# GpSimd gather and scatter of the expert tiles unrolled to a fixed tile count, with index lists read in place and the surplus trips released by VectorE

A Trainium2 kernel in raw Bass, reviewed for correctness before it was run.

## The reference

~~~python
import numpy as np
import jax
import jax.numpy as jnp
def _softmax(x, axis=-1):
    return jax.nn.softmax(x, axis=axis)
def _gelu(x):
    return jax.nn.gelu(x, approximate=True)
def _silu(x):
    return jax.nn.silu(x)
def _sigmoid(x):
    return jax.nn.sigmoid(x)
def _layernorm(x, axis=-1, eps=1e-05):
    m = jnp.mean(x, axis=axis, keepdims=True)
    v = jnp.var(x, axis=axis, keepdims=True)
    return (x - m) / jnp.sqrt(v + eps)
def _scatter_add(tgt, idx, src, axis=0):
    return tgt.at[idx].add(src)
def _segment_sum(src, seg, n):
    return jax.ops.segment_sum(src, seg, n)
kernel_name = 'mk_xattn_ffn_d1_seqx_r8_371e19'
def setup_inputs(seed: int=0):
    np.random.seed(seed)
    _w = jnp.asarray
    def _rec_inputs():
        import jax
        import jax.numpy as jnp
        _rk = jax.random.key(seed)
        x = 7.22e-05 + 1 * jax.random.normal(jax.random.fold_in(_rk, 1), (32, 64, 128), jnp.float32)
        _lenS = 64 - jax.random.randint(jax.random.fold_in(_rk, 7), (32,), 0, max(1, 64 // 4) + 1, jnp.int32)
        _lenS2 = 64 - jax.random.randint(jax.random.fold_in(_rk, 8), (32,), 0, max(1, 64 // 4) + 1, jnp.int32)
        _ctx_1024P = jax.random.normal(jax.random.fold_in(_rk, 11), (32, 16, 128), jnp.float32)
        _ctx_1024c = jax.random.dirichlet(jax.random.fold_in(_rk, 511), 0.3 * jnp.ones((16,), jnp.float32), (32, 64))
        _ctx_1024t = jnp.einsum('bsk,bkd->bsd', _ctx_1024c, _ctx_1024P)
        _ctx_1024t = _ctx_1024t * jax.lax.rsqrt(jnp.mean(jnp.square(_ctx_1024t)) + 1e-12) * 0.953939
        ctx_1024 = 4.13588e-05 + 0.999923 * (_ctx_1024t + 0.3 * jax.random.normal(jax.random.fold_in(_rk, 611), (32, 64, 128), jnp.float32))
        return (x, ctx_1024)
    x, ctx_1024 = _rec_inputs()
    def _L0_xattn_setup():
        import jax, jax.numpy as jnp
        import numpy as np
        R = 3.9
        STRENGTH = 0.1
        N_ITER = 10
        I0 = 1.0
        OMEGA = 1.0
        KWAVE = 2.0
        ALPHA_BASE = 1.0
        LC = 0.5
        DE = 2.0
        CHIRP_N = 1
        AMIN = 0.1
        AMAX = 3.0
        FD = 1.5
        T = 0.0
        ATT_ALPHA = 1.5
        EPS = 1e-10
        FCI = 0.7
        STAB = 0.8
        DEMAND = 0.6
        BASE = 0.5
        SENS = 1.0
        DECAY = 0.1
        B, S, D4 = (4, 256, 128)
        def hamilton(a, b):
            aw, ax, ay, az = jnp.split(a, 4, axis=-1)
            bw, bx, by, bz = jnp.split(b, 4, axis=-1)
            w = aw * bw - ax * bx - ay * by - az * bz
            x = aw * bx + ax * bw + ay * bz - az * by
            y = aw * by - ax * bz + ay * bw + az * bx
            z = aw * bz + ax * by - ay * bx + az * bw
            return jnp.concatenate([w, x, y, z], axis=-1)
        key = jax.random.key(seed)
        ks = jax.random.split(key, 8)
        sc = 0.02
        return {'query': jax.random.normal(ks[0], (B, S, D4), jnp.float32), 'memory': jax.random.normal(ks[1], (B, S, D4), jnp.float32), 'Wq': jax.random.normal(ks[2], (D4, D4), jnp.float32) * sc, 'bq': jnp.zeros((D4,), jnp.float32), 'Wk': jax.random.normal(ks[3], (D4, D4), jnp.float32) * sc, 'bk': jnp.zeros((D4,), jnp.float32), 'Wv': jax.random.normal(ks[4], (D4, D4), jnp.float32) * sc, 'bv': jnp.zeros((D4,), jnp.float32)}
    _L0_xattn_all = _L0_xattn_setup()
    _L0_xattn_in = {k: v for k, v in _L0_xattn_all.items() if k in ('Wq', 'bq', 'Wk', 'bk', 'Wv', 'bv')}
    del _L0_xattn_all
    def _L0_ffn_setup():
        import jax, jax.numpy as jnp
        import numpy as np
        D_MODEL = 128
        NUM_EXPERTS = 8
        TOP_K = 2
        B, S = (1, 256)
        key = jax.random.key(seed)
        ks = jax.random.split(key, 8)
        sd = 1.0 / np.sqrt(D_MODEL)
        x = jax.random.normal(ks[0], (B, S, D_MODEL), dtype=jnp.float32)
        gate_w = jax.random.normal(ks[1], (D_MODEL, NUM_EXPERTS), dtype=jnp.float32) * sd
        gate_b = jnp.zeros((NUM_EXPERTS,), dtype=jnp.float32)
        w1 = jax.random.normal(ks[2], (NUM_EXPERTS, D_MODEL, 8 * D_MODEL), dtype=jnp.float32) * sd
        b1 = jnp.zeros((NUM_EXPERTS, 8 * D_MODEL), dtype=jnp.float32)
        w2 = jax.random.normal(ks[3], (NUM_EXPERTS, 4 * D_MODEL, D_MODEL), dtype=jnp.float32) * (1.0 / np.sqrt(4 * D_MODEL))
        b2 = jnp.zeros((NUM_EXPERTS, D_MODEL), dtype=jnp.float32)
        return {'x': x, 'gate_w': gate_w, 'gate_b': gate_b, 'w1': w1, 'b1': b1, 'w2': w2, 'b2': b2}
    _L0_ffn_all = _L0_ffn_setup()
    _L0_ffn_in = {k: v for k, v in _L0_ffn_all.items() if k in ('gate_w', 'gate_b', 'w1', 'b1', 'w2', 'b2')}
    del _L0_ffn_all
    return {'x': x, 'ctx_1024': ctx_1024, 'L0_xattn_Wq': _L0_xattn_in['Wq'], 'L0_xattn_bq': _L0_xattn_in['bq'], 'L0_xattn_Wk': _L0_xattn_in['Wk'], 'L0_xattn_bk': _L0_xattn_in['bk'], 'L0_xattn_Wv': _L0_xattn_in['Wv'], 'L0_xattn_bv': _L0_xattn_in['bv'], 'L0_ffn_gate_w': _L0_ffn_in['gate_w'], 'L0_ffn_gate_b': _L0_ffn_in['gate_b'], 'L0_ffn_w1': _L0_ffn_in['w1'], 'L0_ffn_b1': _L0_ffn_in['b1'], 'L0_ffn_w2': _L0_ffn_in['w2'], 'L0_ffn_b2': _L0_ffn_in['b2']}
def reference(x, ctx_1024, L0_xattn_Wq, L0_xattn_bq, L0_xattn_Wk, L0_xattn_bk, L0_xattn_Wv, L0_xattn_bv, L0_ffn_gate_w, L0_ffn_gate_b, L0_ffn_w1, L0_ffn_b1, L0_ffn_w2, L0_ffn_b2):
    import jax
    import jax.numpy as jnp
    def _L0_xattn_ref(query, memory, Wq, bq, Wk, bk, Wv, bv):
        import jax, jax.numpy as jnp
        import numpy as np
        R = 3.9
        STRENGTH = 0.1
        N_ITER = 10
        I0 = 1.0
        OMEGA = 1.0
        KWAVE = 2.0
        ALPHA_BASE = 1.0
        LC = 0.5
        DE = 2.0
        CHIRP_N = 1
        AMIN = 0.1
        AMAX = 3.0
        FD = 1.5
        T = 0.0
        ATT_ALPHA = 1.5
        EPS = 1e-10
        FCI = 0.7
        STAB = 0.8
        DEMAND = 0.6
        BASE = 0.5
        SENS = 1.0
        DECAY = 0.1
        B, S, D4 = (4, 256, 128)
        def hamilton(a, b):
            aw, ax, ay, az = jnp.split(a, 4, axis=-1)
            bw, bx, by, bz = jnp.split(b, 4, axis=-1)
            w = aw * bw - ax * bx - ay * by - az * bz
            x = aw * bx + ax * bw + ay * bz - az * by
            y = aw * by - ax * bz + ay * bw + az * bx
            z = aw * bz + ax * by - ay * bx + az * bw
            return jnp.concatenate([w, x, y, z], axis=-1)
        s = jax.nn.sigmoid(jnp.linalg.norm(query, axis=-1))
        for _ in range(N_ITER):
            s = R * s * (1.0 - s)
        q = query * (1.0 + STRENGTH * (s[..., None] - 0.5))
        seq = q.shape[1]
        alpha = float(np.clip(ALPHA_BASE * (1.0 + LC * (FD - DE) / DE), AMIN, AMAX))
        beta = 2 * CHIRP_N + 1 - 2 * FD
        lam = jnp.arange(seq, dtype=q.dtype) / seq
        wave = I0 * jnp.sin(OMEGA * T + alpha * lam) * jnp.cos(OMEGA * T - KWAVE * lam + beta * lam ** 2)
        q = q * (1.0 + 0.1 * wave[None, :, None])
        dop = (1 - DECAY) * BASE + DECAY * jax.nn.sigmoid(jnp.float32(FCI * SENS))
        ser = (1 - DECAY) * BASE + DECAY * jax.nn.sigmoid(jnp.float32(STAB * SENS))
        nor = (1 - DECAY) * BASE + DECAY * jax.nn.sigmoid(jnp.float32(DEMAND * SENS))
        mem = memory * (0.4 * dop + 0.3 * ser + 0.3 * nor)
        Q = q @ Wq.T + bq
        K = mem @ Wk.T + bk
        V = mem @ Wv.T + bv
        Qf = jnp.fft.fft(Q, axis=-2)
        Kf = jnp.fft.fft(K, axis=-2)
        Vf = jnp.fft.fft(V, axis=-2)
        kidx = jnp.arange(seq, dtype=jnp.float32)
        filt = jnp.exp(1j * ATT_ALPHA * jnp.arctan(jnp.log(kidx + EPS)))[None, :, None]
        QK = hamilton(Qf * filt, Kf * filt)
        QKV = hamilton(QK, Vf * filt)
        attended = jnp.fft.ifft(QKV, axis=-2).real.astype(query.dtype)
        return attended
    def _L0_ffn_ref(x, gate_w, gate_b, w1, b1, w2, b2):
        import jax, jax.numpy as jnp
        import numpy as np
        D_MODEL = 128
        NUM_EXPERTS = 8
        TOP_K = 2
        B, S = (1, 256)
        gate_logits = jnp.einsum('bsd,de->bse', x, gate_w) + gate_b
        weights, indices = jax.lax.top_k(gate_logits, TOP_K)
        weights = jax.nn.softmax(weights, axis=-1)
        h = jnp.einsum('bsd,edh->ebsh', x, w1) + b1[:, None, None, :]
        xh, gh = jnp.split(h, 2, axis=-1)
        act = jax.nn.silu(gh) * xh
        out_e = jnp.einsum('ebsf,efd->ebsd', act, w2) + b2[:, None, None, :]
        out_e = jnp.transpose(out_e, (1, 2, 0, 3))
        sel = jnp.take_along_axis(out_e, indices[..., None], axis=2)
        return jnp.sum(sel * weights[..., None], axis=2)
    x = x + _L0_xattn_ref(_layernorm(x, axis=-1), ctx_1024, L0_xattn_Wq, L0_xattn_bq, L0_xattn_Wk, L0_xattn_bk, L0_xattn_Wv, L0_xattn_bv)
    x = x + _L0_ffn_ref(_layernorm(x, axis=-1), L0_ffn_gate_w, L0_ffn_gate_b, L0_ffn_w1, L0_ffn_b1, L0_ffn_w2, L0_ffn_b2)
    return x
_drawn_inputs = setup_inputs
def setup_inputs(seed=0):
    import zlib
    import numpy as np
    out = dict(_drawn_inputs(seed))
    spreads = {'L0_xattn_bq': (0.0, 0.1),
     'L0_xattn_bk': (0.0, 0.1),
     'L0_xattn_bv': (0.0, 0.1),
     'L0_ffn_gate_b': (0.0, 0.8),
     'L0_ffn_b1': (0.0, 0.8),
     'L0_ffn_b2': (0.0, 2.0)}
    factors = {'L0_ffn_gate_w': 3.343, 'L0_ffn_w1': 2.751, 'L0_ffn_w2': 2.906}
    for name, (base, spread) in spreads.items():
        noise = np.random.default_rng([zlib.crc32(name.encode()), seed]).standard_normal(out[name].shape)
        drawn = base * np.exp(spread * noise) if base else spread * noise
        out[name] = jnp.asarray(drawn.astype(out[name].dtype))
    for name, factor in factors.items():
        out[name] = (out[name] * factor).astype(out[name].dtype)
    return out
~~~

## The kernel before

This version passed the check below.

Parts that the change does not touch are left out, as marked.

~~~python
from contextlib import ExitStack
import numpy as np
import concourse.bass as bass
from concourse import mybir
F32 = mybir.dt.float32
F32R = mybir.dt.float32r
BF16 = mybir.dt.bfloat16
I32 = mybir.dt.int32
ALU = mybir.AluOpType
ACT = mybir.ActivationFunctionType
AX = mybir.AxisListType.X
P = 128
BATCH, SEQ, D = 32, 64, 128
TOK = BATCH * SEQ
NT = TOK // P
G = NT // 2
SLOTS = SEQ // 2
E = 8
FF = 512
FC = FF // P
CH = 2
XT = 256
MAX_TILES = (CH * TOK - E) // XT + E
HALVES = XT // P
AHEAD = 3
NCOL = HALVES * (MAX_TILES + AHEAD)
HOT_STARTS = (0, NT // 4, NT // 2, NT - NT // 4, NT - NT // 8)
HOT_PARTS = tuple(zip(HOT_STARTS, HOT_STARTS[1:] + (NT,)))
QUAD = D // 4
TURNS = (range(0, 4), range(4, 8), range(8, 12), range(12, 14), range(14, NT))
NEG = -3.0e38
LN_EPS = 1e-5
BACK = ((0, 3), (3, 8), (8, 13), (13, NT))
LOGISTIC_R, LOGISTIC_N = 3.9, 10
_W = [("ident", 128), ("fwd", 2 * 128), ("alt", 2 * 2), ("wave", 1), ("dc", 3 * 128),
      ("inv", 2 * 3 * 128), ("tri", 128), ("ones", 128), ("iota", 128), ("pcol", CH),
      ("rev", E), ("steps", E), ("reset", E * NT), ("dummy", NCOL)]
COL, _at = {}, 0
# ... lines 39 to 41 left out
NCONST = _at
NFIRST = COL["inv"][0]
FROM_RE = {(0, 0, 0): (0, 1), (0, 0, 1): (2, 1), (1, 0, 0): (2, -1), (1, 0, 1): (0, 1),
           (0, 1, 0): (1, 1), (0, 1, 1): (3, 1), (1, 1, 0): (3, 1), (1, 1, 1): (1, -1)}
FROM_IM = {(0, 0, 0): (1, -1), (0, 0, 1): (3, -1), (1, 0, 0): (3, -1), (1, 0, 1): (1, 1),
           (0, 1, 0): (0, 1), (0, 1, 1): (2, 1), (1, 1, 0): (2, -1), (1, 1, 1): (0, 1)}
def constants():
# ... lines 49 to 68 left out
    weight = np.array([cubed[0]] + [cubed[j] + np.conj(cubed[SEQ - j]) for j in range(1, SLOTS)])
    turn = weight[:, None] * np.exp(2j * np.pi * np.outer(k, s) / SEQ) / SEQ / 2
    inv = np.zeros((P, 2, 3, P))
    for b in range(4):
# ... lines 73 to 81 left out
    put("wave", np.tile(1.0 + 0.1 * wave, 2))
# ... lines 83 to 85 left out
    put("iota", np.tile(np.arange(P), (P, 1)))
    put("pcol", np.arange(P)[:, None] + P * np.arange(CH)[None, :])
    put("rev", np.tile(E - np.arange(E), (P, 1)))
    put("steps", np.tile(XT * np.arange(E), (P, 1)))
    reset = np.ones((P, E, NT))
    reset[:, :, 0] = 0
    put("reset", reset)
    put("dummy", CH + CH * TOK + P * np.arange(NCOL)[None, :] + np.arange(P)[:, None])
    dc = np.zeros((P, 3, P))
    for part in range(3):
# ... lines 96 to 102 left out
class Steps:
    def __init__(self, eng, sem):
        self.eng, self.sem, self.n, self.base = eng, sem, 0, 0
    def done(self, ins):
        ins.then_inc(self.sem, 1)
        self.n += 1
    def settle(self):
        self.eng.wait_ge(self.sem, self.base + self.n)
    def enter(self, at, per_body):
        self.start, self.per_body = self.n, per_body
# ... lines 113 to 116 left out
def build(nc, x, ctx_in, wq, bq, wk, bk, wv, bv, gate_w, gate_b, w1, b1, w2, b2, cst, nyq, out, mem_scale):
    xn_dram = nc.dram_tensor("xn_rows", [TOK, D], F32, kind="Internal").ap()
    y_rows = CH * TOK + P * NCOL
    y_dram = nc.dram_tensor("y_rows", [y_rows, D], F32, kind="Internal").ap()
    tiles = lambda ap: ap.rearrange("(t p) d -> p t d", p=P)
    x_t, ctx_t, out_t, xn_t = tiles(x), tiles(ctx_in), tiles(out), tiles(xn_dram)
    with ExitStack() as ctx:
        def sb(name, shape, dt=F32):
            return ctx.enter_context(nc.sbuf_tensor(name, shape, dt))
        def sem(name):
            return ctx.enter_context(nc.semaphore(name))
# ... lines 128 to 149 left out
        w2_sb = sb("w2_sb", [P, E * FC, D])
        pair_in = lambda ap: ap.rearrange("p (e t) d -> p e (t d)", e=2)
        w1_pair = [pair_in(x1_sb[:]), w1_spare[:], pair_in(x_sb), pair_in(q_sb)]
        b1_rows = sb("b1_rows", [E * 2 * FC, P])
        b2_sb = sb("b2_sb", [P, E, D])
        b1_col = sb("b1_col", [P, E * 2 * FC])
        stats = sb("stats", [P, NT, 6])
        tok = sb("tok", [P, 16, NT])
        spec = sb("spec", [P, 2, 2, 2, P])
        spec_n = sb("spec_n", [P, 2, BATCH])
        q_basis = sb("q_basis", [P, 2, 256])
        prod1 = sb("prod1", [P, 4, 256])
        half1 = sb("half1", [P, 4, 128])
        prod2 = sb("prod2", [P, 4, 256])
        half2 = sb("half2", [P, 4, 128])
        mat = sb("mat", [P, 2, 2, 64])
        mat2 = sb("mat2", [P, 2, 2, 64])
        sums = sb("sums", [P, 2, 14 * QUAD])
        q_n = sb("q_n", [BATCH, 128])
        prod_n = sb("prod_n", [BATCH, 2, 256])
        half_n = sb("half_n", [BATCH, 2, 128])
        mat_n = sb("mat_n", [BATCH, 2, 64])
        sums_n = sb("sums_n", [P, 2, 64])
        logit = sb("logit", [P, NT, E])
        logit2 = sb("logit2", [P, NT, E])
        rt = sums[:].rearrange("p a b -> p (a b)")[:, 0:6 * NT * E].rearrange("p (n t e) -> p n t e", n=6, e=E)
        hot = sb("hot", [P, CH, NT, E])
        chosen = sb("chosen", [P, E, NT])
        ranks = sb("ranks", [P, E, NT])
        slot_e = sb("slot_e", [P, E, NT])
        ex = sb("ex", [P, 10, E])
        ex2 = sb("ex2", [P, E, E])
        rowsum = sb("rowsum", [P, E], BF16)
        tri_b = sb("tri_b", [P, P], BF16)
        ones_b = sb("ones_b", [P, P], BF16)
        bounds = sb("bounds", [P, E], I32)
        slot = sb("slot", [P, CH * NT])
        slot_i = sb("slot_i", [P, 3, CH * NT], I32)
        slot_f = sb("slot_f", [P, 2, CH * NT], BF16)
        iota_b = sb("iota_b", [P, P], BF16)
        hot_lo = shared_a[:].bitcast(BF16).rearrange("p (n q) -> p n q", q=P)
        hot_hi = basis[:].rearrange("p s m d -> p (s m d)")[:, 0:CH * NT * NCOL // 2].bitcast(BF16).rearrange(
            "p (n c) -> p n c", c=NCOL)
        hot_val = shared_b[:].bitcast(BF16).rearrange("p (n a c) -> p n a c", a=2, c=NCOL)
        by_choice = lambda ap: ap.rearrange("p (j t) a c -> p j t a c", j=CH)
        row = sb("row", [P, 6, NCOL])
        lists_all = sb("lists_all", [P, MAX_TILES + 2 * AHEAD, 2, HALVES], I32)
        taken, taken_a = sb("taken", [1, 2]), sb("taken_a", [1, 1])
        lists_now = sb("lists_now", [P, 2, 2, HALVES], I32)
        xg, y_sb = spec[:, 0], spec[:, 1]
        xT_hi = sb("xT_hi", [P, XT], F32R)
        xT_lo = sb("xT_lo", [P, XT], F32R)
        act, silu = prod1, prod2
        x_now = sb("x_now", [P, HALVES, D])
        y_in = xq[:].rearrange("p j t d -> p (j t) d").rearrange("p (t j) d -> p t j d", j=CH)
        x1T = res = ctx_sb
        x1T_bank = lambda t: t // 4 if t < NT - 2 else 0
        bank = ctx.enter_context(nc.psum_tensor("bank", [P, 8, 512], F32))
        def C(name, rows=P):
            return const[0:rows, COL[name][0]:COL[name][1]]
        def sums_from(m2, s):
            n0 = m2[:, 0].rearrange("p q (c d) -> p q c d", d=QUAD)
            n1 = m2[:, 1].rearrange("p q (c d) -> p q c d", d=QUAD)
            add = s.rearrange("p (q r d) -> p q r d", q=2, d=QUAD)[:, :, 0:5:4]
            sub = s[:, 3 * QUAD:9 * QUAD].rearrange("p (q r d) -> p q r d", q=2, d=QUAD)[:, :, 0:3:2]
            return (add, n0[:, :, ::-1], n1), (sub, n0[:, ::-1, ::-1], n1[:, ::-1])
        const_in, rest_in, ctx_in_s, w_in, small_in = (sem(n) for n in ("const_in", "rest_in", "ctx_in", "w_in", "small_in"))
        x_in = [sem(f"x_in{c}") for c in range(2)]
        bias_in, b1_in, w1_hi_ready, w1_ready = (sem(n) for n in ("bias_in", "b1_in", "w1_hi_ready", "w1_ready"))
        w1_in = [sem(f"w1_in{i}") for i in range(4)]
        ident_ready, bias_split, warm_ready, w1_first_hi = (sem(n) for n in ("ident_ready", "bias_split", "warm_ready", "w1_first_hi"))
        w2_in, nyq_in, padded = sem("w2_in"), sem("nyq_in"), sem("padded")
        w_turned, basis_ready, parts_ready, bias_ready, b1_turned, b1_ready = (
            sem(n) for n in ("w_turned", "basis_ready", "parts_ready", "bias_ready", "b1_turned", "b1_ready"))
        v_step, p_step, a_step = sem("v_step"), sem("p_step"), sem("a_step")
        var_ready, sd_ready, norm_ready, exp_ready, scale_ready = (
            sem(n) for n in ("var_ready", "sd_ready", "norm_ready", "exp_ready", "scale_ready"))
        q_ready, nyq_dft, nyq_spec, nyq_proj, nyq_q, nyq_sums = (
            sem(n) for n in ("q_ready", "nyq_dft", "nyq_spec", "nyq_proj", "nyq_q", "nyq_sums"))
        q_basis_ready, last_sums = sem("q_basis_ready"), sem("last_sums")
        dft_done, spec_ready, qk_done, v_done, prod1_ready, half1_ready, prod2_ready, half2_ready, sums_ready, att_done, x1_ready = (
            sem(n) for n in ("dft_done", "spec_ready", "qk_done", "v_done", "prod1_ready", "half1_ready", "prod2_ready",
                             "half2_ready", "sums_ready", "att_done", "x1_ready"))
        var2_ready, sd2_ready, scale2_ready, xn_ready, xn_out, x1_turned, x1T_ready, gate_done = (
            sem(n) for n in ("var2_ready", "sd2_ready", "scale2_ready", "xn_ready", "xn_out", "x1_turned",
                             "x1T_ready", "gate_done"))
        gap_ready, gap_exp, rowsum_ready, counted, bounds_ready, hot_hi_ready, hot_p_ready, hot_c_ready, hots_ready, listed, rows_ready = (
            sem(n) for n in ("gap_ready", "gap_exp", "rowsum_ready", "counted", "bounds_ready", "hot_hi_ready", "hot_p_ready", "hot_c_ready", "hots_ready",
                             "listed", "rows_ready"))
        gathered = [[sem(f"gathered{par}{h}") for h in range(HALVES)] for par in range(2)]
        scattered = [[sem(f"scattered{par}{h}") for h in range(HALVES)] for par in range(2)]
        x_moved, xT_turned, xT_hi_ready, xT_ready, up_done, silu_ready, act_ready, down_done, y_ready = (
            sem(n) for n in ("x_moved", "xT_turned", "xT_hi_ready", "xT_ready", "up_done", "silu_ready", "act_ready", "down_done", "y_ready"))
        lists_taken = sem("lists_taken")
        y_in_s = [sem(f"y_in{c}") for c in range(4)]
        p_ready, second_ready, res_ready, out_done = (sem(n) for n in ("p_ready", "second_ready", "res_ready", "out_done"))
        block = ctx.enter_context(nc.Block())
        @block.sync
        def _(sp):
            for c in range(2):
                sp.dma_start(x_sb[:, 8 * c:8 * c + 8, :], x_t[:, 8 * c:8 * c + 8, :]).then_inc(x_in[c], 16)
            sp.dma_start(ctx_sb[:], ctx_t).then_inc(ctx_in_s, 16)
            sp.wait_ge(x_in[1], 16)
            sp.dma_start(w1_pair[0], w1[0:2].rearrange("e d h -> d e h")).then_inc(w1_in[0], 16)
            sp.dma_start(const[:, NFIRST:], cst[:, NFIRST:]).then_inc(rest_in, 16)
            sp.wait_ge(padded, 3)
            sp.dma_start(nyq_inv[0:BATCH, :], nyq).then_inc(nyq_in, 16)
            def load_w1(i):
                sp.dma_start(w1_pair[i], w1[2 * i:2 * i + 2].rearrange("e d h -> d e h")).then_inc(w1_in[i], 16)
            load_w1(1)
            sp.dma_start(b2_sb[:].rearrange("p e d -> p (e d)"),
                         b2.rearrange("e d -> (e d)").partition_broadcast(P)).then_inc(small_in, 16)
            sp.dma_start(w2_sb[:], w2.rearrange("e (c f) d -> f (e c) d", f=P)).then_inc(w2_in, 16)
            sp.wait_ge(x1_ready, G)
            load_w1(2)
            for c in range(4):
                sp.wait_ge(xn_ready, 4 * (c + 1))
                sp.dma_start(xn_t[:, 4 * c:4 * c + 4, :], q_sb[:, 4 * c:4 * c + 4, :]).then_inc(xn_out, 16)
            sp.wait_ge(xn_out, 64)
            load_w1(3)
            sp.wait_ge(bounds_ready, 1)
            last = sp.value_load(bounds[0:1, E - 1:E], min_val=E, max_val=MAX_TILES)
            for h in range(HALVES):
                sp.wait_ge(scattered[0][h], ((last + 1) // 2) * 16 + 16)
                sp.wait_ge(scattered[1][h], (last // 2) * 16 + 32)
            sp.wait_ge(w1_ready, E)
            y_back = y_dram[0:CH * TOK].rearrange("(p t j) d -> p t j d", t=NT, j=CH)
            for c, (first, end) in enumerate(BACK):
                sp.dma_start(y_in[:, first:end], y_back[:, first:end]).then_inc(y_in_s[c], 16)
            for c, (first, end) in enumerate(BACK):
                sp.wait_ge(res_ready, c + 1)
                sp.dma_start(out_t[:, first:end, :], res[:, first:end, :]).then_inc(out_done, 16)
            sp.wait_ge(out_done, 64)
        @block.scalar
        def _(a):
            a.dma_start(const[:, 0:NFIRST], cst[:, 0:NFIRST]).then_inc(const_in, 16)
            for i, w in enumerate((wq, wk, wv)):
                a.dma_start(w_raw[:, i, :], w).then_inc(w_in, 16)
            for i, b in enumerate((bq, bk, bv)):
                a.dma_start(bias_col[:, i:i + 1], b.unsqueeze(1)).then_inc(bias_in, 16)
            a.dma_start(b1_rows[:], b1.rearrange("e (c f) -> (e c) f", f=P)).then_inc(b1_in, 16)
# ... lines 291 to 294 left out
            nc.scalar.activation(tok[:, 6, :], tok[:, 1, :], ACT.Sqrt, scale=float(D)).then_inc(sd_ready, 1)
            nc.scalar.activation(taken_a[:], tok[0:1, 2, 0:1], ACT.Exp)
            a.wait_ge(norm_ready, 1)
            nc.scalar.activation(tok[:, 7, :], tok[:, 5, :], ACT.Exp, scale=-1.0).then_inc(exp_ready, 1)
# ... lines 299 to 343 left out
            keep_q(G - 1, 1)
            nc.scalar.activation(taken_a[:], C("pcol", 1)[:, 0:1], ACT.Sqrt)
            def keep_x1T(n, tiles):
                a.wait_ge(x1_turned, n)
# ... lines 348 to 360 left out
            for j in range(CH):
                n = slice(j * NT, (j + 1) * NT)
                a.wait_ge(hot_hi_ready, j + 1)
                nc.scalar.activation(hot_val[:, n, 0, :], hot_hi[:, n], ACT.Copy, scale=C("pcol")[:, j:j + 1]).then_inc(hot_p_ready, 1)
            for t in range(NT):
                nc.scalar.activation(by_choice(hot_val)[:, :, t, 1, :], hot_hi.rearrange("p (j t) c -> p j t c", j=CH)[:, :, t, :],
                                     ACT.Copy, scale=float(t + 1)).then_inc(hot_c_ready, 1)
            for e in range(4, E):
                high_part(e)
            nc.scalar.activation(taken_a[:], C("pcol", 1)[:, 0:1], ACT.Silu)
            def keep_xT_hi(n):
                a.wait_ge(xT_turned, n + 1)
                nc.scalar.activation(xT_hi[:], bank[:, 4, 0:XT], ACT.Copy).then_inc(xT_hi_ready, 1)
            a.wait_ge(bounds_ready, 1)
            ends = [a.value_load(bounds[0:1, e:e + 1], min_val=e + 1, max_val=MAX_TILES) for e in range(E)]
            keep_xT_hi(0)
            a.wait_ge(b1_ready, 1)
            for e in range(E):
                with a.Fori(ends[e - 1] if e else 0, ends[e]) as t:
                    for c in range(FC):
                        a.wait_ge(up_done, FC * t + c + 1)
# ... lines 382 to 391 left out
        def _(v):
# ... lines 393 to 398 left out
            def ln_moments(part):
# ... lines 400 to 403 left out
                st.settle()
                st.done(ts(tok[:, 0, part], tok[:, 0, part], 0.5, None, ALU.mult))
                st.done(tt(tok[:, 1, part], tok[:, 1, part], tok[:, 1, part], ALU.mult))
                op(stt, tok[:, 1, part], tok[:, 1, part], D / 4.0, tok[:, 2, part], ALU.mult, ALU.add)
                st.settle()
                st.done(ts(tok[:, 2, part], tok[:, 1, part], 1.0 / D, LN_EPS, ALU.mult, ALU.add))
                return ts(tok[:, 1, part], tok[:, 1, part], 1.0 / D, None, ALU.mult)
            def ln_rstd(part):
                st.done(nc.vector.reciprocal(tok[:, 4, part], tok[:, 3, part]))
# ... lines 413 to 435 left out
            v.wait_ge(exp_ready, 1)
            op(ts, tok[:, 8, :], tok[:, 7, :], 1.0, None, ALU.add)
            op(nc.vector.reciprocal, tok[:, 8, :], tok[:, 8, :])
            op(ts, tok[:, 7, :], tok[:, 8, :], -1.0, 1.0, ALU.mult, ALU.add)
# ... lines 440 to 448 left out
            for (r, ri, c), (part, sign) in FROM_RE.items():
                at = r * 128 + ri * 64 + c * QUAD
                ts(bbasis[0:9, at:at + QUAD], parts[:, part * QUAD:(part + 1) * QUAD], float(sign), None,
                   ALU.mult).then_inc(bias_ready, 1)
            def low_part(e):
# ... lines 454 to 478 left out
            def residual(g, par):
                v.wait_ge(att_done, g + 1)
                pair = bass.ds(2 * g, 2)
                tt(x1_sb[:, pair, :], x_sb[:, pair, :], bank[:, 6 + par, 0:256].rearrange("p (t d) -> p t d", t=2),
                   ALU.add).then_inc(x1_ready, 1)
            def residual_stats(g):
                v.wait_ge(x1_ready, g + 1)
                for j in range(2):
                    st.done(nc.vector.bn_stats(stats[:, bass.ds(2 * g + j, 1), :], x1_sb[:, bass.ds(2 * g + j, 1), :]))
            def add_halves(prod, half):
                st.done(tt(half[:], prod[:, :, 0:128], prod[:, :, 128:256], ALU.add))
            def stage(g, par, residuals, beside=None):
                qk = bank[:, 2 + par, :].rearrange("p (s n) -> p s n", s=2)
                left = q_basis[:, par, :].rearrange("p (n d) -> p n d", n=4)
# ... lines 493 to 546 left out
            ln_moments(every).then_inc(var2_ready, 1)
            by_tile_e = lambda ap: ap.rearrange("p (t e) -> p t e", e=E)
            over_e = lambda ap: ap.unsqueeze(2).to_broadcast([P, NT, E])
            over_t = lambda ap: ap.unsqueeze(1).to_broadcast([P, NT, E])
            rev = over_t(C("rev"))
            v.wait_ge(gate_done, NT + 1)
# ... lines 553 to 571 left out
            st.settle()
            by_e = lambda ap: ap.rearrange("p t e -> p e t")
            st.done(tt(chosen[:], by_e(hot[:, 0]), by_e(hot[:, 1]), ALU.add))
            tt(tok[:, 12, :], tok[:, 15, :], tok[:, 11, :], ALU.subtract).then_inc(gap_ready, 1)
# ... lines 576 to 583 left out
            op(nc.vector.tensor_reduce, ex[:, 1, :], ex2[:], AX, ALU.add)
            op(ts, ex[:, 1, :], ex[:, 1, :], 1.0, None, ALU.max)
            op(nc.vector.tensor_tensor_scan, ex[:, 2, :], C("ones")[:, 0:E], ex[:, 1, :], 0.0, ALU.mult, ALU.add)
            op(tt, ex[:, 3, :], ex[:, 2, :], ex[:, 1, :], ALU.subtract)
            cp(bounds[:], ex[:, 2, :]).then_inc(bounds_ready, 1)
            op(stt, ex[:, 4, :], ex[:, 3, :], float(XT), bank[:, 3, 0:E], ALU.mult, ALU.add)
            op(tt, slot_e[:], ranks[:], chosen[:], ALU.subtract)
# ... lines 591 to 598 left out
            st.settle()
            st.done(ts(slot_i[:, 1, :], slot_i[:, 0, :], 7, None, ALU.logical_shift_right))
            st.done(ts(slot_i[:, 2, :], slot_i[:, 0, :], P - 1, None, ALU.bitwise_and))
            op(cp, slot_f[:], slot_i[:, 1:3, :])
            st.settle()
# ... lines 604 to 609 left out
            for first, end in HOT_PARTS:
                shape_lo = [P, CH, end - first, P]
                tt(hot_lo.rearrange("p (j t) q -> p j t q", j=CH)[:, :, first:end],
                   iota_b[:].unsqueeze(1).unsqueeze(1).to_broadcast(shape_lo),
                   slot_lo[:, :, first:end].unsqueeze(3).to_broadcast(shape_lo), ALU.is_equal).then_inc(hots_ready, 1)
            by_tile = lambda ap: ap.rearrange("p (t h) -> p t h", h=HALVES)
            v.wait_ge(listed, 1)
            op(cp, row[:, 5, :], bank[:, 7, 0:NCOL])
# ... lines 618 to 622 left out
            st.settle()
            ts(lists_all[:, 0:MAX_TILES + AHEAD, 0, :], by_tile(row[:, 4, :]), 0.0, None, ALU.max).then_inc(rows_ready, 1)
            op(ts, row[:, 5, :], row[:, 5, :], float(NT), -1.0, ALU.mult, ALU.add)
            op(tt, row[:, 5, :], row[:, 5, :], bank[:, 7, NCOL:2 * NCOL], ALU.add)
            op(stt, row[:, 2, :], row[:, 3, :], (CH * NT - 1.0 / P) / CH, row[:, 5, :], ALU.mult, ALU.add)
            st.settle()
            stt(lists_all[:, AHEAD:, 1, :], by_tile(row[:, 2, :]), float(CH), by_tile(row[:, 1, :]), ALU.mult, ALU.add).then_inc(rows_ready, 1)
            def keep_xT(n):
                v.wait_ge(xT_hi_ready, n + 1)
                tt(xT_lo[:], bank[:, 4, 0:XT], xT_hi[:].bitcast(F32), ALU.subtract).then_inc(xT_ready, 1)
            def move_x(n):
                cp(x_now[:], xg[:, bass.ds(n % 2, 1)].rearrange("p o h d -> p (o h) d")).then_inc(x_moved, 1)
            def end_of(e):
                return v.value_load(bounds[0:1, e:e + 1], min_val=e + 1, max_val=MAX_TILES)
            v.wait_ge(bounds_ready, 1)
            ends = [end_of(0), end_of(1)]
            v.wait_ge(w1_ready, 2)
            for e in range(2, 4):
                low_part(e)
            for h in range(HALVES):
                v.wait_ge(gathered[0][h], 16)
            move_x(0)
            keep_xT(0)
            for h in range(HALVES):
                v.wait_ge(gathered[1][h], 16)
            move_x(1)
            ends.append(end_of(2))
            for e in range(E):
                with v.Fori(ends[e - 1] if e else 0, ends[e]) as t:
                    v.wait_ge(down_done, t + 1)
                    for c in range(FC):
                        v.wait_ge(silu_ready, FC * t + c + 1)
                        stt(act[:, c, :], bank[:, c, 0:XT], b1_col[:, e * 2 * FC + c:e * 2 * FC + c + 1],
                            silu[:, c, :], ALU.add, ALU.mult).then_inc(act_ready, 1)
                    keep_xT(t + 1)
                    v.wait_ge(down_done, t + 2)
                    for h in range(HALVES):
                        v.wait_ge(scattered[0][h], (t // 2) * 16 + 16)
                        v.wait_ge(scattered[1][h], ((t + 1) // 2) * 16 + 16)
                    tt(y_sb[:, bass.ds(t % 2, 1)].rearrange("p o h d -> p (o h) d"), bank[:, 5:7, 0:D],
                       b2_sb[:, e:e + 1, :].to_broadcast([P, HALVES, D]), ALU.add).then_inc(y_ready, 1)
                    for h in range(HALVES):
                        v.wait_ge(gathered[0][h], (t // 2) * 16 + 32)
                        v.wait_ge(gathered[1][h], ((t + 1) // 2) * 16 + 16)
                    move_x(t + 2)
                if e < 4:
                    low_part(e + 4)
                if e + 3 < E:
                    ends.append(end_of(e + 3))
            v.wait_ge(gap_exp, 1)
            op(ts, tok[:, 5, :], tok[:, 13, :], 1.0, None, ALU.add)
            op(nc.vector.reciprocal, tok[:, 6, :], tok[:, 5, :])
            st.settle()
            tt(tok[:, 7, :], tok[:, 13, :], tok[:, 6, :], ALU.mult).then_inc(p_ready, 1)
            st.settle()
            for c, (first, end) in enumerate(BACK):
                v.wait_ge(y_in_s[c], 16)
                for t in range(first, end):
                    st.done(stt(res[:, t, :], y_in[:, t, 0, :], tok[:, 6, t:t + 1], x1_sb[:, t, :], ALU.mult, ALU.add))
                st.settle()
                v.wait_ge(second_ready, end)
                tt(res[:, first:end, :], res[:, first:end, :], y_in[:, first:end, 1, :], ALU.add).then_inc(res_ready, 1)
        @block.gpsimd
        def _(p):
            st = Steps(p, p_step)
            tt = nc.gpsimd.tensor_tensor
            p.wait_ge(bias_in, 48)
            copy = nc.gpsimd.tensor_copy
            def chain(fn, *args):
                if st.n:
                    st.settle()
                st.done(fn(*args))
            chain(copy, bias_part[:, 0:3], bias_col[:])
            chain(tt, bias_rest[:], bias_col[:], bias_part[:, 0:3], ALU.subtract)
            chain(copy, bias_part[:, 3:6], bias_rest[:])
            st.settle()
            tt(bias_part[:, 6:9], bias_rest[:], bias_part[:, 3:6], ALU.subtract).then_inc(bias_split, 1)
            def finish(g, par):
                h = half2[:].rearrange("p (i q) n -> p i q n", i=2)
                p.wait_ge(prod2_ready, g + 1)
                tt(half2[:], prod2[:, :, 0:128], prod2[:, :, 128:256], ALU.add).then_inc(half2_ready, 1)
                p.wait_ge(half2_ready, g + 1)
                st.done(tt(mat2[:, :, 0, :], h[:, :, 0, 0:64], h[:, :, 1, 64:128], ALU.subtract))
                st.done(tt(mat2[:, :, 1, :], h[:, :, 0, 64:128], h[:, :, 1, 0:64], ALU.add))
                st.settle()
                if g >= 2:
                    p.wait_ge(att_done, g - 1)
                (o, n0, n1), (o2, m0, m1) = sums_from(mat2, sums[:, par])
                st.done(tt(o, n0, n1, ALU.add))
                tt(o2, m0, m1, ALU.subtract).then_inc(sums_ready, 1)
                st.settle()
            for g in range(G - 1):
                finish(g, g % 2)
            for n, (par, h) in enumerate((par, h) for par, h in ((0, 0), (0, 1), (1, 0), (1, 1), (1, 0), (1, 1))):
                at = CH * TOK + P * HALVES * MAX_TILES + 32 * n
                p.dma_start(y_dram[at:at + 32], const[0:32, 0:D]).then_inc(scattered[par][h], 16)
            p.wait_ge(bounds_ready, 1)
            last = p.value_load(bounds[0:1, E - 1:E], min_val=E, max_val=MAX_TILES)
            p.wait_ge(rows_ready, 1)
            def take_waits(cell):
                tt(taken[:, cell:cell + 1], C("pcol", 1)[:, 0:1], C("pcol", 1)[:, 0:1], ALU.add)
            def gather(par, offsets):
                for h in range(HALVES):
                    nc.gpsimd.indirect_dma_start(
                        out=xg[:, par, h, :], out_offset=None, in_=xn_dram,
                        in_offset=bass.IndirectOffsetOnAxis(ap=offsets[:, h:h + 1], axis=0)).then_inc(gathered[par][h], 16)
            def take_lists(t, par, pair):
                p.wait_ge(x_moved, t + 2)
                for h in range(HALVES):
                    p.wait_ge(scattered[par][h], 16 * pair + 16 * (1 + par))
                nc.gpsimd.tensor_copy(lists_now[:, par], lists_all[:, bass.ds(t + AHEAD, 1)].rearrange(
                    "p o k h -> p (o k) h")).then_inc(lists_taken, 1)
                p.wait_ge(lists_taken, t + 1)
            def scatter(t, par):
                p.wait_ge(y_ready, t + 2)
                take_waits(1)
                for h in range(HALVES):
                    nc.gpsimd.indirect_dma_start(
                        out=y_dram, out_offset=bass.IndirectOffsetOnAxis(ap=lists_now[:, par, 1, h:h + 1], axis=0),
                        in_=y_sb[:, par, h, :], in_offset=None).then_inc(scattered[par][h], 16)
            p.wait_ge(xn_out, 64)
            gather(0, lists_all[:, 0, 0])
            gather(1, lists_all[:, 1, 0])
            p.wait_ge(x_moved, 1)
            gather(0, lists_all[:, 2, 0])
            p.wait_ge(rows_ready, 2)
            with p.Fori(0, last // 2) as i:
                for par in range(2):
                    t = 2 * i + par
                    take_lists(t, par, i)
                    take_waits(0)
                    gather(1 - par, lists_now[:, par, 0])
                    scatter(t, par)
            with p.If(last % 2 == 1):
                take_lists(last - 1, 0, last // 2)
                scatter(last - 1, 0)
        @block.tensor
        def _(pe):
            pe.sem_inc(act_ready, FC)
            pe.sem_inc(down_done, 1)
            pe.sem_inc(y_ready, 1)
            mm, tr = nc.tensor.matmul, nc.tensor.transpose
            ident = C("ident")
            def keep_warm(times):
                for _ in range(times):
                    mm(bank[:, 0, 0:256], warm[:, 0:P], warm[:], start=True, stop=True)
            pe.wait_ge(warm_ready, 1)
            keep_warm(64)
            pe.wait_ge(const_in, 16)
            pe.wait_ge(w_in, 48)
            for i in range(3):
                last = tr(bank[:, 6, i * D:(i + 1) * D], w_raw[:, i, :], ident)
            last.then_inc(w_turned, 1)
            def nyquist(s, src, tiles):
                for t in tiles:
                    if s == 0:
                        pe.wait_ge(q_ready, t + 1)
                    last = mm(bank[:, 7, s * BATCH + 2 * t:s * BATCH + 2 * t + 2], src[:, t, :],
                              C("alt")[:, 2 * s:2 * s + 2], start=True, stop=True, skip_group_check=True)
                return last
            keep_warm(17)
            pe.wait_ge(ctx_in_s, 16)
            for t in range(0, NT - 4):
                nyquist(1, ctx_sb, [t])
                keep_warm(2)
            pe.wait_ge(bias_split, 1)
            pe.wait_ge(ident_ready, 1)
            mm(bank[0:9, 5, 128:256], bias_part[:], ident_b[:], start=True, stop=True, skip_group_check=True).then_inc(parts_ready, 1)
            pe.wait_ge(b1_in, 16)
            tr(bank[:, 3, 0:E * 2 * FC], b1_rows[:], ident[0:E * 2 * FC, 0:E * 2 * FC]).then_inc(b1_turned, 1)
            def dft(g):
                if g >= 2:
                    pe.wait_ge(spec_ready, g - 1)
                y = bank[:, g % 2, :].rearrange("p (s r n) -> p s r n", s=2, r=2)
                for s, src in ((1, ctx_sb), (0, q_sb)):
                    if s == 0:
                        pe.wait_ge(q_ready, 2 * g + 2)
                    for j in range(2):
                        last = mm(y[:, s, :, 64 * j:64 * j + 64], src[:, 2 * g + j, :],
                                  C("fwd")[:, 128 * s:128 * s + 128].rearrange("p (r n) -> p r n", r=2), start=True, stop=True)
                last.then_inc(dft_done, 1)
            def project(g):
                if g >= 2:
# ... lines 806 to 897 left out
            mm(bank[:, 3, E:2 * E], ones_b[:], rowsum[:], start=True, stop=True).then_inc(counted, 1)
            pe.wait_ge(bounds_ready, 1)
            ends = [pe.value_load(bounds[0:1, e:e + 1], min_val=e + 1, max_val=MAX_TILES) for e in range(E)]
            pe.wait_ge(hot_p_ready, CH)
            for t in range(NT):
# ... lines 903 to 910 left out
            def turn_x():
                for h in range(HALVES):
                    last = tr(bank[:, 4, h * P:(h + 1) * P], x_now[:, h, :], ident)
                last.then_inc(xT_turned, 1)
# ... lines 915 to 917 left out
            heat(6)
            pe.wait_ge(x_moved, 1)
            turn_x()
            heat(2)
            pe.wait_ge(w2_in, 16)
            for e in range(E):
                pe.wait_ge(w1_ready, e + 1)
                with pe.Fori(ends[e - 1] if e else 0, ends[e]) as t:
                    pe.wait_ge(xT_hi_ready, t + 1)
                    for c in range(FC):
# ... lines 928 to 936 left out
                        last.then_inc(up_done, 1)
                    pe.wait_ge(x_moved, t + 2)
                    turn_x()
                    pe.wait_ge(y_ready, t + 1)
                    for c in range(FC):
                        pe.wait_ge(act_ready, FC * t + FC + c + 1)
                        for h in range(HALVES):
                            last = mm(bank[:, 5 + h, 0:D], act[:, c, h * P:(h + 1) * P], w2_sb[:, e * FC + c, :],
                                      start=(c == 0), stop=(c == FC - 1))
                    last.then_inc(down_done, 1)
_INS = ["x", "ctx_1024", "L0_xattn_Wq", "L0_xattn_bq", "L0_xattn_Wk", "L0_xattn_bk", "L0_xattn_Wv", "L0_xattn_bv",
        "L0_ffn_gate_w", "L0_ffn_gate_b", "L0_ffn_w1", "L0_ffn_b1", "L0_ffn_w2", "L0_ffn_b2"]
def kernel(**inputs):
    import concourse.bacc as bacc
    from concourse.bass_utils import run_bass_kernel_spmd as run
    nc = bacc.Bacc("TRN2", target_bir_lowering=False, num_devices=1)
    arrays, args = {}, []
    for name in _INS:
# ... lines 955 to 958 left out
        args.append(nc.dram_tensor(f"in_{name}", arr.shape, mybir.dt.from_np(arr.dtype), kind="ExternalInput").ap())
    cst, nyq, mem_scale = constants()
    for name, arr in (("const_table", cst), ("const_nyquist", nyq)):
        arrays[name] = arr
        args.append(nc.dram_tensor(name, arr.shape, F32, kind="ExternalInput").ap())
    out = nc.dram_tensor("out_0", (TOK, D), F32, kind="ExternalOutput").ap()
# ... lines 965 to 968 left out
~~~

## The change

The GpSimd stream no longer loads the tile count, copies index lists or runs a dynamic loop. It is unrolled over all `MAX_TILES` = 23 tiles, and each indirect DMA reads its offsets directly from `lists_all`. VectorE still runs only the real tiles. It then waits for its own last increments and raises `y_ready` and `x_moved` by `MAX_TILES`, so the surplus GpSimd trips run through, gathering clamped rows into `xg` and scattering into dummy rows of `y_dram`. The aim is to remove register work, list copies and placeholder instructions from the GpSimd critical path.

~~~diff
--- before.py
+++ after.py
@@ -193,10 +193,9 @@
         hot_val = shared_b[:].bitcast(BF16).rearrange("p (n a c) -> p n a c", a=2, c=NCOL)
         by_choice = lambda ap: ap.rearrange("p (j t) a c -> p j t a c", j=CH)
         row = sb("row", [P, 6, NCOL])
         lists_all = sb("lists_all", [P, MAX_TILES + 2 * AHEAD, 2, HALVES], I32)
-        taken, taken_a = sb("taken", [1, 2]), sb("taken_a", [1, 1])
-        lists_now = sb("lists_now", [P, 2, 2, HALVES], I32)
+        taken_a = sb("taken_a", [1, 1])
         xg, y_sb = spec[:, 0], spec[:, 1]
         xT_hi = sb("xT_hi", [P, XT], F32R)
         xT_lo = sb("xT_lo", [P, XT], F32R)
         act, silu = prod1, prod2
@@ -239,9 +238,8 @@
         gathered = [[sem(f"gathered{par}{h}") for h in range(HALVES)] for par in range(2)]
         scattered = [[sem(f"scattered{par}{h}") for h in range(HALVES)] for par in range(2)]
         x_moved, xT_turned, xT_hi_ready, xT_ready, up_done, silu_ready, act_ready, down_done, y_ready = (
             sem(n) for n in ("x_moved", "xT_turned", "xT_hi_ready", "xT_ready", "up_done", "silu_ready", "act_ready", "down_done", "y_ready"))
-        lists_taken = sem("lists_taken")
         y_in_s = [sem(f"y_in{c}") for c in range(4)]
         p_ready, second_ready, res_ready, out_done = (sem(n) for n in ("p_ready", "second_ready", "res_ready", "out_done"))
         block = ctx.enter_context(nc.Block())
         @block.sync
@@ -668,8 +666,12 @@
                 if e < 4:
                     low_part(e + 4)
                 if e + 3 < E:
                     ends.append(end_of(e + 3))
+            v.wait_ge(y_ready, ends[E - 1] + 1)
+            v.wait_ge(x_moved, ends[E - 1] + 2)
+            v.sem_inc(y_ready, MAX_TILES)
+            v.sem_inc(x_moved, MAX_TILES)
             v.wait_ge(gap_exp, 1)
             op(ts, tok[:, 5, :], tok[:, 13, :], 1.0, None, ALU.add)
             op(nc.vector.reciprocal, tok[:, 6, :], tok[:, 5, :])
             st.settle()
@@ -715,48 +717,31 @@
                 finish(g, g % 2)
             for n, (par, h) in enumerate((par, h) for par, h in ((0, 0), (0, 1), (1, 0), (1, 1), (1, 0), (1, 1))):
                 at = CH * TOK + P * HALVES * MAX_TILES + 32 * n
                 p.dma_start(y_dram[at:at + 32], const[0:32, 0:D]).then_inc(scattered[par][h], 16)
-            p.wait_ge(bounds_ready, 1)
-            last = p.value_load(bounds[0:1, E - 1:E], min_val=E, max_val=MAX_TILES)
             p.wait_ge(rows_ready, 1)
-            def take_waits(cell):
-                tt(taken[:, cell:cell + 1], C("pcol", 1)[:, 0:1], C("pcol", 1)[:, 0:1], ALU.add)
-            def gather(par, offsets):
+            def gather(t):
                 for h in range(HALVES):
                     nc.gpsimd.indirect_dma_start(
-                        out=xg[:, par, h, :], out_offset=None, in_=xn_dram,
-                        in_offset=bass.IndirectOffsetOnAxis(ap=offsets[:, h:h + 1], axis=0)).then_inc(gathered[par][h], 16)
-            def take_lists(t, par, pair):
-                p.wait_ge(x_moved, t + 2)
-                for h in range(HALVES):
-                    p.wait_ge(scattered[par][h], 16 * pair + 16 * (1 + par))
-                nc.gpsimd.tensor_copy(lists_now[:, par], lists_all[:, bass.ds(t + AHEAD, 1)].rearrange(
-                    "p o k h -> p (o k) h")).then_inc(lists_taken, 1)
-                p.wait_ge(lists_taken, t + 1)
-            def scatter(t, par):
-                p.wait_ge(y_ready, t + 2)
-                take_waits(1)
+                        out=xg[:, t % 2, h, :], out_offset=None, in_=xn_dram,
+                        in_offset=bass.IndirectOffsetOnAxis(ap=lists_all[:, t, 0, h:h + 1], axis=0)).then_inc(gathered[t % 2][h], 16)
+            def scatter(t):
                 for h in range(HALVES):
                     nc.gpsimd.indirect_dma_start(
-                        out=y_dram, out_offset=bass.IndirectOffsetOnAxis(ap=lists_now[:, par, 1, h:h + 1], axis=0),
-                        in_=y_sb[:, par, h, :], in_offset=None).then_inc(scattered[par][h], 16)
+                        out=y_dram, out_offset=bass.IndirectOffsetOnAxis(ap=lists_all[:, t + AHEAD, 1, h:h + 1], axis=0),
+                        in_=y_sb[:, t % 2, h, :], in_offset=None).then_inc(scattered[t % 2][h], 16)
             p.wait_ge(xn_out, 64)
-            gather(0, lists_all[:, 0, 0])
-            gather(1, lists_all[:, 1, 0])
+            gather(0)
+            gather(1)
             p.wait_ge(x_moved, 1)
-            gather(0, lists_all[:, 2, 0])
+            gather(2)
             p.wait_ge(rows_ready, 2)
-            with p.Fori(0, last // 2) as i:
-                for par in range(2):
-                    t = 2 * i + par
-                    take_lists(t, par, i)
-                    take_waits(0)
-                    gather(1 - par, lists_now[:, par, 0])
-                    scatter(t, par)
-            with p.If(last % 2 == 1):
-                take_lists(last - 1, 0, last // 2)
-                scatter(last - 1, 0)
+            for t in range(MAX_TILES):
+                if t + AHEAD < MAX_TILES + 2:
+                    p.wait_ge(x_moved, t + 2)
+                    gather(t + AHEAD)
+                p.wait_ge(y_ready, t + 2)
+                scatter(t)
         @block.tensor
         def _(pe):
             pe.sem_inc(act_ready, FC)
             pe.sem_inc(down_done, 1)
~~~

## The check

The check is the build for the chip, then a run in the instruction-level simulator with its race detector on. The run must end, and the outputs must be finite and agree with the reference within bounds. The ways it can end:

A. it passes
B. a data race: two accesses to the same memory (SBUF, PSUM or DRAM) that nothing orders, a PSUM bank conflict among them
C. a semaphore race: a wait that different increments can meet, or an increment or clear that is not ordered with a wait and can change what the wait sees
D. deadlock or hang: instructions wait on each other for ever, whether the build finds the cycle, the simulator stops, or the run times out
E. NaN or inf turns up in an output or on the way
F. wrong values: finite, but they differ from the reference by more than the check allows
G. a read of memory that was never written or still holds another tile's data, or an access out of bounds
H. the build refuses the kernel: no space, an operand or instruction that the hardware rules do not allow, or a check of the builder such as low-precision accumulation
I. the chip stops the program with an error

## The review, before the run

**Numbers.** TOK = 2048, NT = 16, MAX_TILES = 15 + 8 = 23, NCOL = 52. `last` is the run-time tile count. About 16 full tiles plus eight rounding tails puts it near 20.

**Lists.**
- Gather t reads `lists_all[:, t, 0]` for t ≤ 24, and entries 0..25 are written.
- Scatter t reads `lists_all[:, t + AHEAD, 1]` up to index 25, and entries 3..28 are written.
- The old `lists_now` copy took the same elements, so indexing is unchanged.
- `rows_ready` 1 and 2 still precede the first uses. Safe.

**Dummy rows.** An empty slot gives 4096 + 128·col + p once the −CH term cancels the table's +CH. Tile 22 ends at row 9983 and the pads start at 9984. No real row is overwritten and nothing is out of bounds. Gather rows are clamped with `ALU.max` against 0.

**Real tiles, `xg`.** `p.wait_ge(x_moved, t + 2)` puts gather t+3 after `move_x(t + 1)`. VectorE performed that move only after gather t+1 had landed in the same slot. Safe.

**Real tiles, `y_sb`.** VectorE waits on `scattered` through tile t−2 before it rewrites the slot. Scatter t waits `y_ready` ≥ t+2. Safe without the removed GpSimd waits.

**Counts.**
- `y_ready` ends the loops at 1 + last and `x_moved` at 2 + last. These are exactly the values VectorE waits for before its `sem_inc`, so its pending engine increments are settled.
- PE has passed its own waits on both by then.
- After +23, the largest GpSimd waits (24 and 23) are met.
- For last = 23, gather 24 is issued at t = 21, as `move_x(24)` needs. No deadlock.

**Surplus gathers.** VectorE's last waits on `gathered` cover gathers 0..last+1. Gathers last+2..24 are waited on by nobody.
- With last = 20 these are 22, 23 and 24.
- Gather 22 goes out at t = 19. Gather 24 goes out at t = 21, released by `v.sem_inc(x_moved, MAX_TILES)`.
- Both write `xg[:, 0, h, :]`. No `gathered` wait stands between them, and the jump in `x_moved` proves nothing about gather 22 having landed.
- The Trainium skill's page "DMA: Bandwidth & Descriptors" says that sharing an engine or queue does not order two DMAs and that only the completion semaphore does. This is a write-after-write with no order.
- It exists whenever last ≤ 20, which is likely. For last ≥ 21 the leftover gathers fall in different slots.
- The old loop left at most one such gather, so it had no pair.

**Surplus scatters.**
- Scatter last and scatter last+1 add to the same `scattered[par][h]` as real scatters last−2 and last−1. VectorE's final waits covered scatters only through last−3.
- SyncE waits for the exact real count, for example `((last + 1) // 2) * 16 + 16`. Part increments of a dummy scatter can stand in for part of a real one.
- The read of `y_back` is then not strictly ordered behind the last real scatter. The old code issued no scatter beyond `last`.
- The two pad DMAs on `scattered[1][h]`, with VectorE's first wait at 16, show that the check tolerates some sharing. This makes a pure semaphore report less likely.
- If indirect writes are tracked as the whole `y_dram`, dummy scatters also conflict with SyncE's read.

**Values.** In time order each earlier DMA very probably lands first, since several indirect issues lie between the pairs. Surplus data is never consumed, so wrong numbers or NaN are unlikely.

**Build.** Static offsets, immediate waits before indirect DMAs and register-valued waits all appear in the old version. Only the larger `sem_inc` immediate is new.

**Least trusted place.** The tail of `for t in range(MAX_TILES)`, where `gather(t + AHEAD)` reuses an `xg` slot with no wait on the previous gather. If the checker treats one GpSimd queue as in order, this closes and the version passes.

Chances: A 0.37, B 0.39, C 0.16, D 0.02, E 0.01, F 0.02, G 0.01, H 0.02, I 0.00.

Forecast: B.

## The result

The version failed with a semaphore race.

~~~text
SemaphoreRace: SP (I-3376) waits for semaphore $178 scattered00 >= 192, which can be met by Pool (I-1815) (incremented it to 16), Pool (I-1853) (incremented it to 32), Pool (I-1881) (incremented it to 48), Pool (I-1909) (incremented it to 64), Pool (I-1937) (incremented it to 80), Pool (I-1965) (incremented it to 96), Pool (I-1993) (incremented it to 112), Pool (I-2021) (incremented it to 128), Pool (I-2049) (incremented it to 144), Pool (I-2077) (incremented it to 160), Pool (I-2105) (incremented it to 176), Pool (I-2133) (incremented it to 192) and also by Pool (I-1815) (incremented it to 16), Pool (I-1853) (incremented it to 32), Pool (I-1881) (incremented it to 48), Pool (I-1909) (incremented it to 64), Pool (I-1937) (incremented it to 80), Pool (I-1965) (incremented it to 96), Pool (I-1993) (incremented it to 112), Pool (I-2021) (incremented it to 128), Pool (I-2049) (incremented it to 144), Pool (I-2077) (incremented it to 160), Pool (I-2105) (incremented it to 176), Pool (I-2154) (incremented it to 208): on hardware the wait may pass after either.
~~~

## The repair

A later version passed the same check. Against the failing version:

~~~diff
--- before.py
+++ after.py
@@ -720,18 +720,19 @@
                 p.dma_start(y_dram[at:at + 32], const[0:32, 0:D]).then_inc(scattered[par][h], 16)
             p.wait_ge(rows_ready, 1)
             def gather(t):
                 for h in range(HALVES):
                     nc.gpsimd.indirect_dma_start(
                         out=xg[:, t % 2, h, :], out_offset=None, in_=xn_dram,
                         in_offset=bass.IndirectOffsetOnAxis(ap=lists_all[:, t, 0, h:h + 1], axis=0)).then_inc(gathered[t % 2][h], 16)
             def scatter(t):
                 for h in range(HALVES):
+                    p.wait_ge(scattered[t % 2][h], 16 * (t // 2 + 1 + t % 2))
                     nc.gpsimd.indirect_dma_start(
                         out=y_dram, out_offset=bass.IndirectOffsetOnAxis(ap=lists_all[:, t + AHEAD, 1, h:h + 1], axis=0),
                         in_=y_sb[:, t % 2, h, :], in_offset=None).then_inc(scattered[t % 2][h], 16)
             p.wait_ge(xn_out, 64)
             gather(0)
             gather(1)
             p.wait_ge(x_moved, 1)
             gather(2)
             p.wait_ge(rows_ready, 2)
~~~

## Why

**The lines.** The change makes `for t in range(MAX_TILES)` run 23 scatters whatever the real tile count `last` is. It also deletes the GpSimd wait that `take_lists` made before each scatter: `p.wait_ge(scattered[par][h], 16 * pair + 16 * (1 + par))`. What remains directly before a scatter is `p.wait_ge(y_ready, t + 2)`, and `v.sem_inc(y_ready, MAX_TILES)` meets that for every surplus trip.

**Reading the message.** `scattered00` gets 16 from its one pad DMA, then 16 from each `scatter(t)` with even t. Scatter 2k therefore brings it to 32 + 16k.
- The pad is I-1815 (to 16), and scatter 0 is I-1853 (to 32).
- 192 is k = 10, so I-2133 is scatter 20.
- 208 is k = 11, so I-2154 is scatter 22.

SyncE waits for `((last + 1) // 2) * 16 + 16`. The value 192 gives `(last + 1) // 2` = 11, so `last` was 21 or 22. In either case scatter 20 carries real rows and scatter 22 is surplus. The second set in the message is the first with scatter 20 replaced by scatter 22.

**Why nothing orders the two.** Real scatters are ordered through VectorE. On tile t it waits for scatter t−2 before the `y_ready` increment that releases scatter t. Its last in-loop wait on `scattered[0]` is `(t // 2) * 16 + 16` with t = 20 or 21. Both give 176, which covers the even scatters through 18 and not scatter 20.

After the loop VectorE waits on its own `y_ready` and `x_moved` counts, not on `scattered`, and then releases GpSimd. GpSimd can issue scatter 22 while scatter 20 is in flight. Both count towards SyncE's 192, and SyncE then reads `y_back`.

**Why the old version passed.** Its loop and `If` stopped at `last`, so no increment followed the real ones. Its `take_lists` wait also held each scatter until the previous one of that parity had landed. The change removed both at once.

**The repair.** One line was added in `scatter`: `p.wait_ge(scattered[t % 2][h], 16 * (t // 2 + 1 + t % 2))`. For t = 22 it demands 192, so scatter 20 must be complete before scatter 22 can add anything. The odd parity has two pads: t = 1 asks for 32, and t = 21 asks for 192, which is the two pads and scatters 1 to 19.

This is a cure, not a silencing, because SyncE's count can now come only from the pads and scatters it means. On real trips VectorE has already waited for the same value, so the line does its work on the surplus trips.

**What the repair left alone.** The repaired version keeps the static offsets from `lists_all`, the missing `lists_now` copy, the unrolled gathers and both `v.sem_inc` lines, and it passes.

**Not settled.**
- Whether `last` was 21 or 22. At 21, surplus scatter 21 would stand against scatter 19 on the odd semaphores in the same way; the tool printed only one report.
- Why the two unordered pad DMAs on `scattered[1][h]` draw no report at VectorE's first wait for 16.
- The unordered surplus gathers into one `xg` slot need `last` ≤ 20. They did not form in this run, and the repair adds no wait on `gathered` (not run).

## On a chip

It could do harm: the Trainium skill's page "DMA: Bandwidth & Descriptors" says a GpSimd DMA's 16 engines each add 1 on their own, and that two DMAs in flight on one semaphore can fill a count before the first has landed, with stale data seen on trn2. Here SyncE could read `y_back` while some engines still write rows of scatter 20, so output rows could be wrong. How wide the window is was not measured, and no chip run is shown.

## The review in hindsight

The review named the cause but chose another letter. It wrote that "Part increments of a dummy scatter can stand in for part of a real one", and that VectorE's waits "covered scatters only through last−3". Both agree with the message.

The step that went wrong was the discount: the pads on `scattered[1][h]` "show that the check tolerates some sharing. This makes a pure semaphore report less likely." That took one unexplained pass as a rule for a different wait. The pads sit before the loop; the surplus scatters add beyond SyncE's exact final count, where the old code added nothing.

The first choice, two gathers into `xg[:, 0, h, :]`, rested on `last` near 20. The review noted itself that for `last` ≥ 21 "the leftover gathers fall in different slots", and the run had 21 or 22.

Comparing the two conditions would have favoured the semaphore fault over the gathers, though for `last` ≤ 20 both exist and nothing shown says which is reported first. The `xg` pair needs `last` ≤ 20. The semaphore fault exists for every `last` ≤ 22, because scatter `last` always shares its parity with the uncovered scatter `last` − 2.

Asking what the deleted `take_lists` wait had ordered, beyond the reuse of `lists_now`, points to the same place.

## What to carry to other kernels

When a loop with a run-time bound becomes a fixed count with surplus trips, list every semaphore those trips still increment, and find each wait elsewhere that expects an exact count from the real trips. Check that an increment past that count is ordered after the ones the wait means, for example by a wait of its issuer on the earlier DMA's full count. When a wait is deleted because another engine covers the real trips, check separately that something covers the surplus ones.
